# A change to a kernel

A Trainium2 kernel in Tile for eight cores. Each change is traced through the code before it is run; then its result is given, and at the end why.

## The inputs

From the reference program:

~~~python
kernel_name = 'mk_adaln_d1_jaxref_r4_555c22'
~~~

The reference program's inputs, by name, type and shape, before any split over the cores:

~~~text
L0_attn_x: bfloat16 [4, 512, 512]
L0_attn_Wq: bfloat16 [512, 2048]
L0_attn_bq: bfloat16 [2048]
L0_attn_Wk: bfloat16 [512, 2048]
L0_attn_bk: bfloat16 [2048]
L0_attn_Wv: bfloat16 [512, 2048]
L0_attn_bv: bfloat16 [2048]
L0_attn_Wo: bfloat16 [2048, 512]
L0_attn_bo: bfloat16 [512]
L0_ffn_gate_weight: bfloat16 [8, 512]
L0_ffn_w_gate: bfloat16 [8, 352, 512]
L0_ffn_w_up: bfloat16 [8, 352, 512]
L0_ffn_w_down: bfloat16 [8, 512, 352]
L0_ffn_sw_gate: bfloat16 [704, 512]
L0_ffn_sw_up: bfloat16 [704, 512]
L0_ffn_sw_down: bfloat16 [512, 704]
L0_c: bfloat16 [4, 512]
L0_wmod: bfloat16 [512, 3072]
~~~

## The kernel

This version passes the check below. Lines that stand in the diff are not repeated here, as marked.

~~~python
# ... lines 1 to 5 stand in the diff
ACT = mybir.ActivationFunctionType
ALU = mybir.AluOpType
# ... lines 8 to 19 stand in the diff
        "L0_ffn_sw_gate": (MESH, None),
        "L0_ffn_sw_up": (MESH, None),
        "L0_ffn_sw_down": (None, MESH),
    }
def kernel(tc, ins, outs):
    nc = tc.nc
    out = outs[0]
    P = 128
    x_d = ins["L0_attn_x"]
    wq_d, wk_d, wv_d, wo_d = (ins["L0_attn_" + k] for k in ("Wq", "Wk", "Wv", "Wo"))
    bq_d, bk_d, bv_d, bo_d = (ins["L0_attn_" + k] for k in ("bq", "bk", "bv", "bo"))
    gw_d = ins["L0_ffn_gate_weight"]
# ... lines 32 to 37 stand in the diff
        per = pool("per")
        gu = per.tile([P, 8, 2, 4, 440], BF, name="gu")
        wd = per.tile([P, 8, 3, 512], BF, name="wd")
        wdr = pool("drm", space=bass.MemoryType.DRAM).tile([8, 56, 512], BF, name="wdr")
        wdc = per.tile([112, 4, 512], BF, name="wdc")
        ident = per.tile([P, P], BF, name="ident")
        identf = per.tile([P, P], F32, name="identf")
        maskb = per.tile([P, 256], BF, name="maskb")
        x2 = per.tile([P, 2, 512], F32, name="x2")
        gab = per.tile([P, 512], F32, name="gab")
        gbb = per.tile([P, 512], F32, name="gbb")
        modc = per.tile([P, 16], F32, name="modc")
        gwT = per.tile([P, 4, 8], BF, name="gwT")
# ... lines 51 to 99 stand in the diff
                gwr = e.tile([8, 512], BF, name="gwr")
                nc.scalar.dma_start(out=gwr[:], in_=gw_d[:, :])
# ... lines 102 to 108 stand in the diff
                for ib in range(2):
                    nc.sync.dma_start(out=xp[:, ib, :], in_=xr[ib][:, bass.ds(j8_s, 8), :])
                nc.gpsimd.memset(identf[:], 0.0)
                nc.gpsimd.affine_select(out=identf[:], in_=identf[:], compare_op=ALU.not_equal, fill=1.0, base=0,
                                        pattern=[[-1, P]], channel_multiplier=1)
                nc.vector.tensor_copy(ident[:], identf[:])
                it = e.tile([P, 1], I32, name="it")
                it2 = e.tile([P, 1], I32, name="it2")
                nc.gpsimd.iota(it[:], pattern=[[0, 1]], base=0, channel_multiplier=1)
                nc.vector.tensor_scalar(out=it2[:], in0=it[:], scalar1=3, scalar2=3, op0=ALU.arith_shift_right, op1=ALU.logical_shift_left)
                tf = e.tile([P, 2], F32, name="tf")
                nc.vector.tensor_tensor(out=it2[:], in0=it2[:], in1=it[:], op=ALU.add)
                nc.vector.tensor_copy(tf[:, 0:1], it2[:])
# ... lines 122 to 128 stand in the diff
                nc.vector.memset(epst[:], -0.5)
                cf = e.tile([P, 4], F32, name="cf")
                ce = e.tile([P, 4], F32, name="ce")
                nc.vector.tensor_copy(cf[:], cT[:])
                nc.scalar.activation(ce[:], cf[:], ACT.Exp, scale=-1.0)
                nc.vector.tensor_scalar(out=ce[:], in0=ce[:], scalar1=1.0, scalar2=None, op0=ALU.add)
                nc.vector.reciprocal(ce[:], ce[:])
                nc.vector.tensor_mul(cf[:], cf[:], ce[:])
                sc2 = e.tile([P, 4, 2], BF, name="sc2")
                nc.vector.tensor_copy(sc2[:, :, 0], cf[:])
# ... lines 139 to 224 stand in the diff
                        tp = pt.tile([P, 2, 512], BF, name="tp2", tag="tp")
# ... lines 226 to 232 stand in the diff
                        else:
                            nc.scalar.copy(mgu[:, a, hc:hc + 2, :], tp[:, :, 0:440])
                for n in range(4):
                    w = 128 if n < 3 else 56
                    tp = pt.tile([P, 512], BF, name="tp3", tag="tp")
                    for z in range(4):
                        nc.tensor.transpose(tp[0:w, z * P:(z + 1) * P], rawd[:, z, n * P:n * P + w], ident[:])
                    if n < 3:
# ... lines 241 to 279 stand in the diff
                for ib in range(2):
                    nc.gpsimd.tensor_tensor(out=xg[:, ib, :], in0=t0[:], in1=xp[:, ib, :], op=ALU.add)
                bvf = L.tile([P, 16], F32, name="bvf")
                nc.vector.tensor_copy(bvf[:], bvc[:])
                oT = L.tile([P, 16, 256], BF, name="oT")
                for pr in range(8):
                    nm = sp.tile([P, 2, 2], F32, name="nm", tag="nm")
                    sm = sp.tile([P, 2, 2], F32, name="sm", tag="sm")
# ... lines 288 to 301 stand in the diff
                    p0 = pe_.tile([P, 2, 256], BF, name="p0", tag="p0")
                    p1 = pe_.tile([P, 2, 512], BF, name="p1", tag="p1")
                    for z in range(2):
                        nc.vector.tensor_reduce(out=nm[:, 1, z:z + 1], in_=s1[z][:], axis=AX.X, op=ALU.max, negate=True)
                        nc.scalar.activation(p0[:, z, :], s0[:, z, :], ACT.Exp, bias=nm[:, 0, z:z + 1], accum_out=sm[:, 0, z:z + 1])
                        nc.scalar.activation(p1[:, z, :], s1[z][:], ACT.Exp, bias=nm[:, 1, z:z + 1], accum_out=sm[:, 1, z:z + 1])
                    nc.vector.reciprocal(rs[:], sm[:])
                    dg = pe_.tile([P, 2, 2, P], BF, name="dg", tag="dg")
                    for ib in range(2):
                        for z in range(2):
                            nc.gpsimd.tensor_scalar(out=dg[:, ib, z, :], in0=ident[:], scalar1=rs[:, ib, z:z + 1], scalar2=None, op0=ALU.mult)
                    tb = ptb.tile([P, 2, 2, P], F32, name="tb", tag="tb")
                    tbs = pe_.tile([P, 2, 2, P], BF, name="tbs", tag="tbs")
                    o = po.tile([P, 2, 256], F32, name="o", tag="o")
                    tas = []
                    for z in range(2):
                        ta = pta.tile([P, 2, 2, P], F32, name="ta", tag="ta")
                        for sb in range(2):
                            nc.tensor.matmul(ta[:, sb, 0, :], lhsT=p0[:, z, sb * P:(sb + 1) * P], rhs=dg[:, 0, z, :], start=True, stop=True)
                            nc.tensor.matmul(ta[:, sb, 1, :], lhsT=p1[:, z, sb * P:(sb + 1) * P], rhs=dg[:, 1, z, :], start=True, stop=True)
                            nc.tensor.matmul(tb[:, z, sb, :], lhsT=p1[:, z, (2 + sb) * P:(3 + sb) * P], rhs=dg[:, 1, z, :], start=True, stop=True)
                        ts_ = pe_.tile([P, 2, 256], BF, name="tas", tag="tas")
                        nc.vector.tensor_copy(ts_[:], ta[:].rearrange("p a b t -> p a (b t)"))
                        tas.append(ts_)
                    nc.scalar.copy(tbs[:], tb[:])
# ... lines 327 to 341 stand in the diff
            g1 = ppool("g1", bufs=4)
            pg = ppool("pg", bufs=4, space=bass.MemoryType.PSUM)
            py = ppool("py", bufs=1, space=bass.MemoryType.PSUM)
            px = ppool("px", bufs=2, space=bass.MemoryType.PSUM)
            guc = F.tile([P, 4, 2, 4, 2, 56], BF, name="guc")
            for r in range(8):
                nc.gpsimd.tensor_copy(guc[:, r // 2, :, :, r % 2, :], gu[:, r, :, :, 384:440])
            stats = F.tile([P, 2, 6], F32, name="st2")
            mv = F.tile([P, 2, 2], F32, name="mv2")
            rstd = F.tile([P, 2], F32, name="rstd2")
            mh = F.tile([P, 1], F32, name="mh")
            nc.vector.memset(mh[:], -0.5)
            xn = F.tile([P, 2, 512], BF, name="xn2")
            h2 = F.tile([P, 4, 256], BF, name="h2")
            for ib in range(2):
                nc.vector.bn_stats(out=stats[:, ib, :], in_=x2[:, ib, :])
                nc.vector.bn_aggr(out=mv[:, ib, :], in_=stats[:, ib, :])
            nc.vector.tensor_scalar(out=rstd[:], in0=mv[:, :, 1], scalar1=1e-5, scalar2=None, op0=ALU.add)
            nc.gpsimd.tensor_tensor(out=rstd[:], in0=rstd[:], in1=mh[:].to_broadcast([P, 2]), op=ALU.pow)
            for ib in range(2):
                nc.vector.tensor_scalar(out=xn[:, ib, :], in0=x2[:, ib, :], scalar1=mv[:, ib, 0:1], scalar2=rstd[:, ib:ib + 1],
                                        op0=ALU.subtract, op1=ALU.mult)
            for hc in range(4):
                tp = px.tile([P, 256], BF, name="tph", tag="px")
                for ib in range(2):
                    nc.tensor.transpose(tp[:, ib * P:(ib + 1) * P], xn[:, ib, hc * P:(hc + 1) * P], ident[:])
                nc.scalar.activation(h2[:, hc, :], tp[:], ACT.Identity, bias=modc[:, 8 + hc:9 + hc], scale=modc[:, 12 + hc:13 + hc])
            lg = px.tile([P, 2, 8], F32, name="lg", tag="px")
            for ib in range(2):
                for k in range(4):
                    nc.tensor.matmul(lg[:, ib, :], lhsT=h2[:, k, ib * P:(ib + 1) * P], rhs=gwT[:, k, :], start=(k == 0), stop=(k == 3))
            pr_ = F.tile([P, 2, 8], F32, name="prb")
            nmx = F.tile([P, 2], F32, name="nmx")
            zs = F.tile([P, 2], F32, name="zs")
            top = F.tile([P, 2, 8], F32, name="top8")
            sel = F.tile([P, 2, 8], F32, name="sel")
            cw = F.tile([P, 2, 8], BF, name="cw")
            nc.vector.tensor_reduce(out=nmx[:], in_=lg[:], axis=AX.X, op=ALU.max, negate=True)
            for ib in range(2):
                nc.scalar.activation(pr_[:, ib, :], lg[:, ib, :], ACT.Exp, bias=nmx[:, ib:ib + 1], accum_out=zs[:, ib:ib + 1])
            nc.vector.reciprocal(zs[:], zs[:])
            for ib in range(2):
                nc.vector.tensor_scalar(out=pr_[:, ib, :], in0=pr_[:, ib, :], scalar1=zs[:, ib:ib + 1], scalar2=None, op0=ALU.mult)
                nc.vector.max(out=top[:, ib, :], in_=pr_[:, ib, :])
                nc.vector.scalar_tensor_tensor(out=sel[:, ib, :], in0=pr_[:, ib, :], scalar=top[:, ib, 1:2], in1=pr_[:, ib, :],
                                               op0=ALU.is_ge, op1=ALU.mult)
            nc.vector.tensor_tensor(out=zs[:], in0=top[:, :, 0], in1=top[:, :, 1], op=ALU.add)
            nc.vector.tensor_scalar(out=zs[:], in0=zs[:], scalar1=1e-20, scalar2=None, op0=ALU.add)
            nc.vector.reciprocal(zs[:], zs[:])
            for ib in range(2):
                nc.vector.tensor_scalar(out=cw[:, ib, :], in0=sel[:, ib, :], scalar1=zs[:, ib:ib + 1], scalar2=None, op0=ALU.mult)
            cwb = F.tile([P, 8, 256], BF, name="cwb")
            for e_ in range(8):
                cps = px.tile([P, 256], F32, name="cps", tag="px")
                for ib in range(2):
                    nc.tensor.matmul(cps[:, ib * P:(ib + 1) * P], lhsT=cw[:, ib, e_:e_ + 1].to_broadcast([P, P]), rhs=ident[:], start=True, stop=True)
                nc.vector.tensor_copy(cwb[:, e_, :], cps[:])
            y = [py.tile([P, 512], F32, name="y%d" % ib) for ib in range(2)]
            chunks = [(r, k) for r in range(8) for k in range(3)] + [(a, 3) for a in range(4)]
            for idx, (r, k) in enumerate(chunks):
                M = 128 if k < 3 else 112
                ps = pg.tile([P, 2, 256], F32, name="gup", tag="gup")
                for a in range(2):
                    for hc in range(4):
                        if k < 3:
                            w = gu[:, r, a, hc, k * P:(k + 1) * P]
                        else:
                            w = guc[:, r, a, hc].rearrange("p a b -> p (a b)")
                        nc.tensor.matmul(ps[0:M, a, :], lhsT=w, rhs=h2[:, hc, :], start=(hc == 0), stop=(hc == 3))
                s = g1.tile([P, 256], BF, name="sil", tag="sil")
                nc.scalar.activation(s[0:M, :], ps[0:M, 0, :], ACT.Silu)
                g = g1.tile([P, 256], BF, name="gg", tag="gg")
                nc.vector.tensor_tensor(out=g[0:M, :], in0=ps[0:M, 1, :], in1=s[0:M, :], op=ALU.mult)
                if k < 3:
                    n = 128 if k < 2 else 96
                    nc.gpsimd.tensor_tensor(out=g[0:n, :], in0=g[0:n, :], in1=cwb[0:n, r, :], op=ALU.mult)
                for ib in range(2):
                    rhs = wd[:, r, k, :] if k < 3 else wdc[:, r, :]
                    nc.tensor.matmul(y[ib][:], lhsT=g[0:M, ib * P:(ib + 1) * P], rhs=rhs, start=(idx == 0), stop=(idx == len(chunks) - 1))
            ob = F.tile([P, 2, 512], BF, name="ob")
            rec = F.tile([P, 8, 2, 512], BF, name="rec")
            tmp = F.tile([P, 2, 512], F32, name="tmpo")
# ... lines 424 to 433 stand in the diff
                    eng = nc.sync if (r % 2) else nc.scalar
                    eng.dma_start(out=ov[r // 2, ib, :, r % 2], in_=rec[:, r, ib, :])
~~~

## The check

Each version is built for the chip and then run in the instruction-level simulator with its race detector on. The run must end, and the outputs must be finite and agree with the reference within bounds. A version can fail by a data race, a semaphore race, a deadlock, NaN or inf, wrong values, a read of memory that it has not written, or a refusal by the build. The simulator fills memory that was never written with NaN and refuses most reads of bytes that still belong to an earlier tile. Tile gives a tile its slot at its first write; tiles of one tag take their slots in the order in which the code first writes them, while other ready work may be reordered; a deadlock over slots is found when the kernel is built.

## Change 1, to the kernel above

~~~diff
--- before.py
+++ after.py
@@ -1,5 +1,6 @@
 import concourse.bass as bass
 from concourse import mybir
+from concourse.libnrt import PhysicalAddress, get_dma_mask_from_physical, logical_to_physical_core_id
 BF = mybir.dt.bfloat16
 F32 = mybir.dt.float32
 I32 = mybir.dt.int32
@@ -8,12 +9,20 @@
 AX = mybir.AxisListType
 ALL = [list(range(8))]
 MESH = ("core_a", "core_b", "hbm")
+def route(arm, rank):
+    lg = arm.logical - arm.logical % 8 + rank
+    phys = logical_to_physical_core_id(lg, arm.node_id_4, trn_type="TRN2")
+    pa = PhysicalAddress.from_phys(phys, node_id=arm.node_id_4)
+    return dict(pid=pa.pnc, routing_id=pa.rid, dma_engine_mask=get_dma_mask_from_physical(arm.pa.phys, phys))
 def input_shard_spec():
     return {
         "L0_attn_x": (("core_a", "core_b"), None, None),
         "L0_c": (("core_a", "core_b"), None),
         "L0_attn_Wq": (None, "hbm"),
         "L0_attn_bq": ("hbm",),
+        "L0_attn_Wk": (None, "hbm"),
+        "L0_attn_bk": ("hbm",),
+        "L0_attn_Wv": (None, "hbm"),
         "L0_ffn_w_gate": (MESH, None, None),
         "L0_ffn_w_up": (MESH, None, None),
         "L0_ffn_w_down": (MESH, None, None),
@@ -32,6 +41,7 @@
     wmod_d, c_d = ins["L0_wmod"], ins["L0_c"]
     pid_s = nc.sync.partition_id()
     pid_v = nc.vector.partition_id()
+    pid_g = nc.gpsimd.partition_id()
     from contextlib import ExitStack
     with ExitStack() as top:
         pool = lambda name, bufs=1, **k: top.enter_context(tc.tile_pool(name=name, bufs=bufs, **k))
@@ -51,49 +61,54 @@
         with ExitStack() as att:
             apool = lambda name, bufs=1, **k: att.enter_context(tc.tile_pool(name=name, bufs=bufs, **k))
             ap = apool("ap")
-            kT = ap.tile([P, 16, 512], BF, name="kT")
-            vv = ap.tile([P, 4, 2048], BF, name="vv")
+            kT = ap.tile([P, 8, 512], BF, name="kT")
+            vv = ap.tile([P, 4, 1024], BF, name="vv")
+            kTp = ap.tile([P, 8, 512], BF, name="kTp")
+            vvp = ap.tile([P, 4, 1024], BF, name="vvp")
             qT = ap.tile([P, 16, 32, 8], BF, name="qT")
             xp = ap.tile([P, 2, 512], BF, name="xp")
             bqc = ap.tile([P, 8], BF, name="bqc")
-            bkc = ap.tile([P, 16], BF, name="bkc")
+            bkc = ap.tile([P, 8], BF, name="bkc")
             bvc = ap.tile([P, 16], BF, name="bvc")
             bob = ap.tile([P, 512], BF, name="bob")
             with ExitStack() as ph1:
                 ppool = lambda name, bufs=1, **k: ph1.enter_context(tc.tile_pool(name=name, bufs=bufs, **k))
                 e = ppool("early")
-                wp = ppool("wstream", bufs=3)
+                b4 = ppool("b4", bufs=5)
+                mgu = e.tile([P, 2, 4, 440], BF, name="mgu")
+                md = e.tile([P, 3, 512], BF, name="md")
+                mdr = e.tile([56, 512], BF, name="mdr")
                 pp = ppool("pproj", bufs=4, space=bass.MemoryType.PSUM)
                 pt = ppool("ptr", bufs=3, space=bass.MemoryType.PSUM)
                 pm = ppool("pmod", bufs=1, space=bass.MemoryType.PSUM)
-                xs = e.tile([P, 4, 512], BF, name="xs")
+                xs = b4.tile([P, 4, 512], BF, name="xs", tag="b4")
                 nc.sync.dma_start(out=xs[:], in_=x_d[0].rearrange("(n p) d -> p n d", p=P))
                 cT = e.tile([P, 4], BF, name="cT")
                 with nc.allow_non_contiguous_dma(reason="small"):
                     nc.scalar.dma_start(out=cT[:], in_=c_d[0].rearrange("(n p) -> p n", p=P))
-                wm = []
                 wmv = wmod_d.rearrange("(n p) f -> p n f", p=P)
-                for g in range(6):
-                    w = wp.tile([P, 4, 512], BF, name="wm%d" % g, tag="wm", bufs=2)
-                    wm.append(w)
-                for g in (0, 1):
-                    nc.scalar.dma_start(out=wm[g][:], in_=wmv[:, :, g * 512:(g + 1) * 512])
+                raws = []
+                def load_raw(a):
+                    wr, ws = ins["L0_ffn_" + ("w_gate", "w_up")[a]], ins["L0_ffn_" + ("sw_gate", "sw_up")[a]]
+                    raw = b4.tile([P, 4, 512], BF, name="raw%d" % a, tag="b4")
+                    raws.append(raw)
+                    nc.scalar.dma_start(out=raw[:, 0:2, :], in_=wr[0, 0:256].rearrange("(n p) h -> p n h", p=P))
+                    nc.scalar.dma_start(out=raw[0:96, 2, :], in_=wr[0, 256:352])
+                    nc.scalar.dma_start(out=raw[96:128, 2, :], in_=ws[0:32])
+                    nc.scalar.dma_start(out=raw[0:56, 3, :], in_=ws[32:88])
+                def load_wm(g):
+                    w = b4.tile([P, 4, 512], BF, name="wm%d" % g, tag="b4")
+                    nc.sync.dma_start(out=w[:], in_=wmv[:, :, g * 512:(g + 1) * 512])
+                    return w
+                load_raw(0)
+                wm0 = load_wm(0)
+                wm1 = load_wm(1)
+                wk = e.tile([P, 4, 1024], BF, name="wk")
+                wv = e.tile([P, 4, 1024], BF, name="wv")
                 wq = e.tile([P, 4, 1024], BF, name="wq")
-                wkv = []
-                for i in range(8):
-                    w = wp.tile([P, 4, 512], BF, name="wkv%d" % i, tag="wkv", bufs=3)
-                    wkv.append(w)
-                    srcw = (wk_d, wv_d)[i // 4]
-                    nc.sync.dma_start(out=w[:], in_=srcw.rearrange("(n p) f -> p n f", p=P)[:, :, (i % 4) * 512:(i % 4 + 1) * 512])
-                    if i == 1:
-                        nc.sync.dma_start(out=wq[:], in_=wq_d.rearrange("(n p) f -> p n f", p=P))
-                raw = e.tile([P, 2, 4, 512], BF, name="raw")
-                for a, (wr, ws) in enumerate((("w_gate", "sw_gate"), ("w_up", "sw_up"))):
-                    wr, ws = ins["L0_ffn_" + wr], ins["L0_ffn_" + ws]
-                    nc.scalar.dma_start(out=raw[:, a, 0:2, :], in_=wr[0, 0:256].rearrange("(n p) h -> p n h", p=P))
-                    nc.scalar.dma_start(out=raw[0:96, a, 2, :], in_=wr[0, 256:352])
-                    nc.scalar.dma_start(out=raw[96:128, a, 2, :], in_=ws[0:32])
-                    nc.scalar.dma_start(out=raw[0:56, a, 3, :], in_=ws[32:88])
+                for w, d in ((wk, wk_d), (wv, wv_d), (wq, wq_d)):
+                    nc.sync.dma_start(out=w[:], in_=d.rearrange("(n p) f -> p n f", p=P))
+                load_raw(1)
                 rawd = e.tile([P, 4, 440], BF, name="rawd")
                 nc.scalar.dma_start(out=rawd[:, :, 0:352], in_=ins["L0_ffn_w_down"][0].rearrange("(n p) f -> p n f", p=P))
                 nc.scalar.dma_start(out=rawd[:, :, 352:440], in_=ins["L0_ffn_sw_down"].rearrange("(n p) f -> p n f", p=P))
@@ -102,7 +117,8 @@
                 with nc.allow_non_contiguous_dma(reason="small"):
                     nc.scalar.dma_start(out=bqc[:], in_=bq_d.rearrange("(n p) -> p n", p=P))
                     nc.scalar.dma_start(out=bkc[:], in_=bk_d.rearrange("(n p) -> p n", p=P))
-                    nc.scalar.dma_start(out=bvc[:], in_=bv_d.rearrange("(n p) -> p n", p=P))
+                    nc.sync.dma_start(out=bvc[:, 0:8], in_=bv_d.rearrange("(z n p) -> z p n", p=P, z=2)[bass.ds(pid_s % 2, 1)].squeeze(0))
+                    nc.sync.dma_start(out=bvc[:, 8:16], in_=bv_d.rearrange("(z n p) -> z p n", p=P, z=2)[bass.ds(1 - pid_s % 2, 1)].squeeze(0))
                 nc.scalar.dma_start(out=bob[:], in_=bo_d.rearrange("(o f) -> o f", o=1).to_broadcast([P, 512]))
                 xr = x_d[0].rearrange("(i r z) d -> i r z d", i=2, r=16)
                 j8_s = (pid_s % 2) * 8
@@ -122,7 +138,7 @@
                 nc.vector.tensor_scalar(out=tf[:, 1:2], in0=tf[:, 0:1], scalar1=8.0, scalar2=None, op0=ALU.add)
                 tj = e.tile([P, 1], F32, name="tj")
                 nc.vector.tensor_copy(tj[:], tf[:, bass.ds(pid_v % 2, 1)])
-                si = e.tile([P, 256], F32, name="si")
+                si = e.tile([P, 256], BF, name="si", tag="sg")
                 nc.gpsimd.iota(si[:], pattern=[[1, 256]], base=0, channel_multiplier=0, allow_small_or_imprecise_dtypes=True)
                 nc.vector.tensor_scalar(out=maskb[:], in0=si[:], scalar1=tj[:], scalar2=-1e30, op0=ALU.is_gt, op1=ALU.mult)
                 epst = e.tile([P, 1], F32, name="epst")
@@ -139,86 +155,6 @@
                 nc.vector.tensor_sub(sc2[:, :, 1], cf[:], sc2[:, :, 0])
                 scb = e.tile([P, 4, 2, P], BF, name="scb")
                 nc.gpsimd.tensor_copy(scb[:], sc2[:].unsqueeze(3).to_broadcast([P, 4, 2, P]))
-                stats = e.tile([P, 4, 6], F32, name="stats")
-                mv = e.tile([P, 4, 2], F32, name="mv")
-                rstd = e.tile([P, 4], F32, name="rstd")
-                xn = e.tile([P, 4, 512], BF, name="xn")
-                for n in range(4):
-                    nc.vector.bn_stats(out=stats[:, n, :], in_=xs[:, n, :])
-                    nc.vector.bn_aggr(out=mv[:, n, :], in_=stats[:, n, :])
-                nc.vector.tensor_scalar(out=rstd[:], in0=mv[:, :, 1], scalar1=1e-5, scalar2=None, op0=ALU.add)
-                nc.gpsimd.tensor_tensor(out=rstd[:], in0=rstd[:], in1=epst[:].to_broadcast([P, 4]), op=ALU.pow)
-                for n in range(4):
-                    nc.vector.tensor_scalar(out=xn[:, n, :], in0=xs[:, n, :], scalar1=mv[:, n, 0:1], scalar2=rstd[:, n:n + 1],
-                                            op0=ALU.subtract, op1=ALU.mult)
-                for g in (2, 3, 4, 5):
-                    nc.scalar.dma_start(out=wm[g][:], in_=wmv[:, :, g * 512:(g + 1) * 512])
-                def mod_cols(g, slot, plus1):
-                    ps = pm.tile([P, 4, 2], F32, name="pmc", tag="pmod")
-                    for m in range(4):
-                        for k in range(4):
-                            nc.tensor.matmul(ps[:, m, :], lhsT=wm[g][:, k, m * P:(m + 1) * P], rhs=sc2[:, k, :],
-                                             start=(k == 0), stop=(k == 3))
-                    tmp = e.tile([P, 4], F32, name="modt%d" % g)
-                    nc.vector.tensor_copy(tmp[:], ps[:, :, 0])
-                    nc.vector.scalar_tensor_tensor(out=modc[:, slot * 4:slot * 4 + 4], in0=ps[:, :, 1], scalar=plus1, in1=tmp[:],
-                                                   op0=ALU.add, op1=ALU.add)
-                mod_cols(0, 0, 0.0)
-                mod_cols(1, 1, 1.0)
-                def mod_rows(g, dst):
-                    ps = pm.tile([P, 512], F32, name="pmr", tag="pmod")
-                    for k in range(4):
-                        for q in range(2):
-                            nc.tensor.matmul(ps[:], lhsT=scb[:, k, q, :], rhs=wm[g][:, k, :], start=(k == 0 and q == 0), stop=(k == 3 and q == 1))
-                    sg = e.tile([P, 512], F32, name="sg", tag="sg")
-                    nc.vector.tensor_scalar(out=sg[:], in0=ps[:], scalar1=0.0, scalar2=2.0, op0=ALU.is_ge, op1=ALU.mult)
-                    ab = e.tile([P, 512], F32, name="ab", tag="ab")
-                    nc.scalar.activation(ab[:], ps[:], ACT.Abs)
-                    nc.vector.tensor_scalar(out=ab[:], in0=ab[:], scalar1=0.25, scalar2=None, op0=ALU.max)
-                    nc.vector.scalar_tensor_tensor(out=dst[:], in0=sg[:], scalar=-1.0, in1=ab[:], op0=ALU.add, op1=ALU.mult)
-                hT = e.tile([P, 4, 512], BF, name="hT")
-                for hc in range(4):
-                    tp = pt.tile([P, 512], BF, name="tp", tag="tp")
-                    for n in range(4):
-                        nc.tensor.transpose(tp[:, n * P:(n + 1) * P], xn[:, n, hc * P:(hc + 1) * P], ident[:])
-                    nc.scalar.activation(hT[:, hc, :], tp[:], ACT.Identity, bias=modc[:, hc:hc + 1], scale=modc[:, 4 + hc:5 + hc])
-                sc = 1.0 / (128.0 ** 0.5)
-                def k_heads(i):
-                    for hl in range(8):
-                        h = i * 8 + hl
-                        ps = pp.tile([P, 512], F32, name="pk", tag="pp")
-                        for k in range(4):
-                            nc.tensor.matmul(ps[:], lhsT=wkv[h // 4][:, k, (h % 4) * P:(h % 4 + 1) * P], rhs=hT[:, k, :], start=(k == 0), stop=(k == 3))
-                        if h % 2:
-                            nc.vector.tensor_scalar(out=kT[:, h, :], in0=ps[:], scalar1=bkc[:, h:h + 1], scalar2=None, op0=ALU.add)
-                        else:
-                            nc.scalar.activation(kT[:, h, :], ps[:], ACT.Identity, bias=bkf[:, h:h + 1])
-                bkf = e.tile([P, 16], F32, name="bkf")
-                nc.vector.tensor_copy(bkf[:], bkc[:])
-                bqf = e.tile([P, 8], F32, name="bqf")
-                nc.vector.tensor_copy(bqf[:], bqc[:])
-                k_heads(0)
-                for cb in range(8):
-                    ps = pp.tile([P, 512], F32, name="pq", tag="pp")
-                    for k in range(4):
-                        nc.tensor.matmul(ps[:], lhsT=wq[:, k, cb * P:(cb + 1) * P], rhs=hT[:, k, :], start=(k == 0), stop=(k == 3))
-                    nc.vector.tensor_scalar(out=qT[:, :, :, cb], in0=ps[:].rearrange("p (a b) -> p a b", a=16), scalar1=bqf[:, cb:cb + 1],
-                                            scalar2=sc, op0=ALU.add, op1=ALU.mult)
-                k_heads(1)
-                for i in range(2):
-                    for cc in range(2):
-                        for n in range(4):
-                            ps = pp.tile([P, 512], F32, name="pv", tag="pp")
-                            for k in range(4):
-                                nc.tensor.matmul(ps[:], lhsT=hT[:, k, n * P:(n + 1) * P], rhs=wkv[4 + 2 * i + cc][:, k, :], start=(k == 0), stop=(k == 3))
-                            dst = vv[:, n, i * 1024 + cc * 512:i * 1024 + (cc + 1) * 512]
-                            if n % 2:
-                                nc.vector.tensor_copy(dst, ps[:])
-                            else:
-                                nc.scalar.copy(dst, ps[:])
-                mgu = e.tile([P, 2, 4, 440], BF, name="mgu")
-                md = e.tile([P, 3, 512], BF, name="md")
-                mdr = e.tile([56, 512], BF, name="mdr")
                 kk = 0
                 for a in range(2):
                     for hc in range(0, 4, 2):
@@ -226,7 +162,7 @@
                         for z in range(2):
                             for n in range(4):
                                 w = 128 if n < 3 else 56
-                                nc.tensor.transpose(tp[:, z, n * P:n * P + w], raw[0:w, a, n, (hc + z) * P:(hc + z + 1) * P], ident[0:w, 0:w])
+                                nc.tensor.transpose(tp[:, z, n * P:n * P + w], raws[a][0:w, n, (hc + z) * P:(hc + z + 1) * P], ident[0:w, 0:w])
                         kk += 1
                         if kk % 2:
                             nc.vector.tensor_copy(mgu[:, a, hc:hc + 2, :], tp[:, :, 0:440])
@@ -241,39 +177,120 @@
                         nc.vector.tensor_copy(md[:, n, :], tp[:])
                     else:
                         nc.scalar.copy(mdr[:], tp[0:56, :])
-                with tc.collective(replica_groups=ALL, shared_outs=[gu[:], wd[:], wdr[:]], sems=3) as cc:
-                    s0, s1, s2 = cc.sems
-                    i0 = cc.remote_dma_broadcast_einops(gu[:].rearrange("p r a k f -> p r (a k f)"), mgu[:].rearrange("p a k f -> p (a k f)"), remote_sem=s0, repeat="R p f -> S p R f")
-                    i1 = cc.remote_dma_broadcast_einops(wd[:].rearrange("p r a f -> p r (a f)"), md[:].rearrange("p a f -> p (a f)"), remote_sem=s1, repeat="R p f -> S p R f")
-                    i2 = cc.remote_dma_broadcast_einops(wdr[:], mdr[:], remote_sem=s2, repeat="R p f -> S R p f")
-                    cc.wait_inc(s0, i0, acquire=[gu[:]])
-                    cc.wait_inc(s1, i1, acquire=[wd[:]])
-                    cc.wait_inc(s2, i2, acquire=[wdr[:]])
+                cx = ph1.enter_context(tc.collective(replica_groups=ALL, shared_outs=[gu[:], wd[:], wdr[:], kTp[:], vvp[:]], sems=5))
+                if True:
+                    s0, s1, s2, s3, s4 = cx.sems
+                    i0 = cx.remote_dma_broadcast_einops(gu[:].rearrange("p r a k f -> p r (a k f)"), mgu[:].rearrange("p a k f -> p (a k f)"), remote_sem=s0, repeat="R p f -> S p R f")
+                    i1 = cx.remote_dma_broadcast_einops(wd[:].rearrange("p r a f -> p r (a f)"), md[:].rearrange("p a f -> p (a f)"), remote_sem=s1, repeat="R p f -> S p R f")
+                    i2 = cx.remote_dma_broadcast_einops(wdr[:], mdr[:], remote_sem=s2, repeat="R p f -> S R p f")
+                    cx.wait_inc(s0, i0, acquire=[gu[:]])
+                    cx.wait_inc(s1, i1, acquire=[wd[:]])
+                    cx.wait_inc(s2, i2, acquire=[wdr[:]])
                 for q in range(2):
                     nc.sync.dma_start(out=wdc[q * 56:(q + 1) * 56, :, :], in_=wdr[:].rearrange("(a b) p f -> b p a f", b=2)[q])
+                stats = e.tile([P, 4, 6], F32, name="stats")
+                mv = e.tile([P, 4, 2], F32, name="mv")
+                rstd = e.tile([P, 4], F32, name="rstd")
+                xn = b4.tile([P, 4, 512], BF, name="xn", tag="b4")
+                for n in range(4):
+                    nc.vector.bn_stats(out=stats[:, n, :], in_=xs[:, n, :])
+                    nc.vector.bn_aggr(out=mv[:, n, :], in_=stats[:, n, :])
+                nc.vector.tensor_scalar(out=rstd[:], in0=mv[:, :, 1], scalar1=1e-5, scalar2=None, op0=ALU.add)
+                nc.gpsimd.tensor_tensor(out=rstd[:], in0=rstd[:], in1=epst[:].to_broadcast([P, 4]), op=ALU.pow)
+                for n in range(4):
+                    nc.vector.tensor_scalar(out=xn[:, n, :], in0=xs[:, n, :], scalar1=mv[:, n, 0:1], scalar2=rstd[:, n:n + 1],
+                                            op0=ALU.subtract, op1=ALU.mult)
+                def mod_cols(w, slot, plus1):
+                    ps = pm.tile([P, 4, 2], F32, name="pmc", tag="pmod")
+                    for m in range(4):
+                        for k in range(4):
+                            nc.tensor.matmul(ps[:, m, :], lhsT=w[:, k, m * P:(m + 1) * P], rhs=sc2[:, k, :],
+                                             start=(k == 0), stop=(k == 3))
+                    tmp = e.tile([P, 4], F32, name="modt%d" % slot)
+                    nc.vector.tensor_copy(tmp[:], ps[:, :, 0])
+                    nc.vector.scalar_tensor_tensor(out=modc[:, slot * 4:slot * 4 + 4], in0=ps[:, :, 1], scalar=plus1, in1=tmp[:],
+                                                   op0=ALU.add, op1=ALU.add)
+                mod_cols(wm0, 0, 0.0)
+                mod_cols(wm1, 1, 1.0)
+                def mod_rows(w, dst):
+                    ps = pm.tile([P, 512], F32, name="pmr", tag="pmod")
+                    for k in range(4):
+                        for q in range(2):
+                            nc.tensor.matmul(ps[:], lhsT=scb[:, k, q, :], rhs=w[:, k, :], start=(k == 0 and q == 0), stop=(k == 3 and q == 1))
+                    sg = e.tile([P, 512], F32, name="sg", tag="sg")
+                    nc.vector.tensor_scalar(out=sg[:], in0=ps[:], scalar1=0.0, scalar2=2.0, op0=ALU.is_ge, op1=ALU.mult)
+                    nc.scalar.activation(dst[:], ps[:], ACT.Abs)
+                    nc.vector.tensor_scalar(out=dst[:], in0=dst[:], scalar1=0.25, scalar2=None, op0=ALU.max)
+                    nc.vector.scalar_tensor_tensor(out=dst[:], in0=sg[:], scalar=-1.0, in1=dst[:], op0=ALU.add, op1=ALU.mult)
+                hT = e.tile([P, 4, 512], BF, name="hT")
+                for hc in range(4):
+                    tp = pt.tile([P, 512], BF, name="tp", tag="tp")
+                    for n in range(4):
+                        nc.tensor.transpose(tp[:, n * P:(n + 1) * P], xn[:, n, hc * P:(hc + 1) * P], ident[:])
+                    nc.scalar.activation(hT[:, hc, :], tp[:], ACT.Identity, bias=modc[:, hc:hc + 1], scale=modc[:, 4 + hc:5 + hc])
+                hTr = e.tile([P, 4, 512], BF, name="hTr")
+                jg = pid_g % 2
+                nc.gpsimd.tensor_copy(hTr[:, :, 0:256], hT[:, :, bass.ds(jg * 256, 256)])
+                nc.gpsimd.tensor_copy(hTr[:, :, 256:512], hT[:, :, bass.ds(256 - jg * 256, 256)])
+                sc = 1.0 / (128.0 ** 0.5)
+                bkf = e.tile([P, 8], F32, name="bkf")
+                nc.vector.tensor_copy(bkf[:], bkc[:])
+                bqf = e.tile([P, 8], F32, name="bqf")
+                nc.vector.tensor_copy(bqf[:], bqc[:])
+                for h in range(8):
+                    ps = pp.tile([P, 512], F32, name="pk", tag="pp")
+                    for k in range(4):
+                        nc.tensor.matmul(ps[:], lhsT=wk[:, k, h * P:(h + 1) * P], rhs=hT[:, k, :], start=(k == 0), stop=(k == 3))
+                    if h % 2:
+                        nc.vector.tensor_scalar(out=kT[:, h, :], in0=ps[:], scalar1=bkf[:, h:h + 1], scalar2=None, op0=ALU.add)
+                    else:
+                        nc.scalar.activation(kT[:, h, :], ps[:], ACT.Identity, bias=bkf[:, h:h + 1])
+                for n in range(4):
+                    for cc in range(2):
+                        ps = pp.tile([P, 512], F32, name="pv", tag="pp")
+                        for k in range(4):
+                            nc.tensor.matmul(ps[:], lhsT=hT[:, k, n * P:(n + 1) * P], rhs=wv[:, k, cc * 512:(cc + 1) * 512], start=(k == 0), stop=(k == 3))
+                        dst = vv[:, n, cc * 512:(cc + 1) * 512]
+                        if cc:
+                            nc.vector.tensor_copy(dst, ps[:])
+                        else:
+                            nc.scalar.copy(dst, ps[:])
+                if True:
+                    for arm in tc.SwitchCoreId([mybir.EngineType.Pool]):
+                        to = route(arm, (arm.logical % 8) ^ 1)
+                        cx.remote_dma(kTp[:].rearrange("p a b -> p (a b)"), kT[:].rearrange("p a b -> p (a b)"), remote_sem=s3, **to)
+                        cx.remote_dma(vvp[:].rearrange("p a b -> p (a b)"), vv[:].rearrange("p a b -> p (a b)"), remote_sem=s4, **to)
+                        n = bin(to["dma_engine_mask"]).count("1")
+                        cx.wait_inc(s3, n, acquire=[kTp[:]])
+                        cx.wait_inc(s4, n, acquire=[vvp[:]])
+                for cb in range(8):
+                    ps = pp.tile([P, 512], F32, name="pq", tag="pp")
+                    for k in range(4):
+                        nc.tensor.matmul(ps[:], lhsT=wq[:, k, cb * P:(cb + 1) * P], rhs=hTr[:, k, :], start=(k == 0), stop=(k == 3))
+                    nc.vector.tensor_scalar(out=qT[:, :, :, cb], in0=ps[:].rearrange("p (a b) -> p a b", a=16), scalar1=bqf[:, cb:cb + 1],
+                                            scalar2=sc, op0=ALU.add, op1=ALU.mult)
                 tp = pt.tile([P, 4, 8], BF, name="tpg", tag="tp")
                 for k in range(4):
                     nc.tensor.transpose(tp[:, k, :], gwr[:, k * P:(k + 1) * P], ident[0:8, 0:8])
                 nc.vector.tensor_copy(gwT[:], tp[:])
-                mod_rows(2, gab)
-                mod_cols(3, 2, 0.0)
-                mod_cols(4, 3, 1.0)
-                mod_rows(5, gbb)
+                mod_rows(load_wm(2), gab)
+                mod_cols(load_wm(3), 2, 0.0)
+                mod_cols(load_wm(4), 3, 1.0)
+                mod_rows(load_wm(5), gbb)
             with ExitStack() as ph2:
                 ppool = lambda name, bufs=1, **k: ph2.enter_context(tc.tile_pool(name=name, bufs=bufs, reuse_waits="tile", **k))
                 L = ppool("late")
                 sp = ppool("small", bufs=4)
                 pe_ = ppool("pexp", bufs=3)
-                ps1 = ppool("ps1", bufs=2, space=bass.MemoryType.PSUM)
+                ps1 = ppool("ps1", bufs=3, space=bass.MemoryType.PSUM)
                 ps0 = ppool("ps0", bufs=1, space=bass.MemoryType.PSUM)
                 pta = ppool("pta", bufs=2, space=bass.MemoryType.PSUM)
                 ptb = ppool("ptb", bufs=1, space=bass.MemoryType.PSUM)
                 po = ppool("po", bufs=1, space=bass.MemoryType.PSUM)
                 wo = L.tile([P, 16, 512], BF, name="wo")
-                nc.sync.dma_start(out=wo[:], in_=wo_d.rearrange("(n p) f -> p n f", p=P))
-                wos = L.tile([P, 16, 512], BF, name="wos")
-                for h in range(16):
-                    nc.gpsimd.tensor_tensor(out=wos[:, h, :], in0=wo[:, h, :], in1=gab[:], op=ALU.mult)
+                wov = wo_d.rearrange("(z n p) f -> z p n f", p=P, z=2)
+                nc.sync.dma_start(out=wo[:, 0:8, :], in_=wov[bass.ds(pid_s % 2, 1)].squeeze(0))
+                nc.sync.dma_start(out=wo[:, 8:16, :], in_=wov[bass.ds(1 - pid_s % 2, 1)].squeeze(0))
                 xg = L.tile([P, 2, 512], F32, name="xg")
                 t0 = L.tile([P, 512], F32, name="t0")
                 nc.gpsimd.tensor_tensor(out=t0[:], in0=bob[:], in1=gab[:], op=ALU.mult)
@@ -288,14 +305,15 @@
                     rs = sp.tile([P, 2, 2], F32, name="rs", tag="rs")
                     s0 = ps0.tile([P, 2, 256], F32, name="s0", tag="s0")
                     s1 = []
+                    kk_, vv_ = (kT, vv) if pr < 4 else (kTp, vvp)
                     for z in range(2):
                         h = pr * 2 + z
                         q0 = qT[:, h, 0:16, :].rearrange("p a b -> p (a b)")
                         q1 = qT[:, h, 16:32, :].rearrange("p a b -> p (a b)")
-                        nc.tensor.matmul(s0[:, z, :], lhsT=q0, rhs=kT[:, h, 0:256], start=True, stop=False)
+                        nc.tensor.matmul(s0[:, z, :], lhsT=q0, rhs=kk_[:, h % 8, 0:256], start=True, stop=False)
                         nc.tensor.matmul(s0[:, z, :], lhsT=ident[:], rhs=maskb[:], start=False, stop=True)
                         st = ps1.tile([P, 512], F32, name="s1", tag="s1")
-                        nc.tensor.matmul(st[:], lhsT=q1, rhs=kT[:, h, :], start=True, stop=False)
+                        nc.tensor.matmul(st[:], lhsT=q1, rhs=kk_[:, h % 8, :], start=True, stop=False)
                         nc.tensor.matmul(st[:, 256:512], lhsT=ident[:], rhs=maskb[:], start=False, stop=True)
                         s1.append(st)
                     nc.vector.tensor_reduce(out=nm[:, 0, :], in_=s0[:], axis=AX.X, op=ALU.max, negate=True)
@@ -327,15 +345,16 @@
                     for z in range(2):
                         h = pr * 2 + z
                         for sb in range(2):
-                            nc.tensor.matmul(o[:, z, :], lhsT=vv[:, sb, h * P:(h + 1) * P], rhs=tas[z][:, sb, :], start=(sb == 0), stop=False)
+                            nc.tensor.matmul(o[:, z, :], lhsT=vv_[:, sb, (h % 8) * P:(h % 8 + 1) * P], rhs=tas[z][:, sb, :], start=(sb == 0), stop=False)
                         for sb in range(2):
-                            nc.tensor.matmul(o[:, z, P:256], lhsT=vv[:, 2 + sb, h * P:(h + 1) * P], rhs=tbs[:, z, sb, :], start=False, stop=(sb == 1))
+                            nc.tensor.matmul(o[:, z, P:256], lhsT=vv_[:, 2 + sb, (h % 8) * P:(h % 8 + 1) * P], rhs=tbs[:, z, sb, :], start=False, stop=(sb == 1))
                         nc.scalar.activation(oT[:, h, :], o[:, z, :], ACT.Identity, bias=bvf[:, h:h + 1])
                 for ib in range(2):
                     acc = ps1.tile([P, 512], F32, name="acc", tag="s1")
                     for h in range(16):
-                        nc.tensor.matmul(acc[:], lhsT=oT[:, h, ib * P:(ib + 1) * P], rhs=wos[:, h, :], start=(h == 0), stop=(h == 15))
-                    nc.vector.tensor_tensor(out=x2[:, ib, :], in0=acc[:], in1=xg[:, ib, :], op=ALU.add)
+                        nc.tensor.matmul(acc[:], lhsT=oT[:, h, ib * P:(ib + 1) * P], rhs=wo[:, h, :], start=(h == 0), stop=(h == 15))
+                    nc.vector.tensor_tensor(out=x2[:, ib, :], in0=acc[:], in1=gab[:], op=ALU.mult)
+                    nc.vector.tensor_tensor(out=x2[:, ib, :], in0=x2[:, ib, :], in1=xg[:, ib, :], op=ALU.add)
         with ExitStack() as ph3:
             ppool = lambda name, bufs=1, **k: ph3.enter_context(tc.tile_pool(name=name, bufs=bufs, reuse_waits="tile", **k))
             F = ppool("ffn")
@@ -424,10 +443,18 @@
             for ib in range(2):
                 nc.vector.tensor_tensor(out=tmp[:, ib, :], in0=y[ib][:], in1=gbb[:], op=ALU.mult)
                 nc.vector.tensor_tensor(out=ob[:, ib, :], in0=tmp[:, ib, :], in1=x2[:, ib, :], op=ALU.add)
+            rv = rec[:].rearrange("p r a f -> p r (a f)")
             with tc.collective(replica_groups=ALL, shared_outs=[rec[:]], sems=1) as cc:
-                (s0,) = cc.sems
-                i0 = cc.remote_dma_broadcast_einops(rec[:].rearrange("p r a f -> p r (a f)"), ob[:].rearrange("p a f -> p (a f)"), remote_sem=s0, repeat="R p f -> S p R f")
-                cc.wait_inc(s0, i0, acquire=[rec[:]])
+                for arm in tc.SwitchCoreId([mybir.EngineType.Pool]):
+                    me = arm.logical % 8
+                    to = route(arm, 0)
+                    cc.remote_dma(rv[:, me, :], ob[:].rearrange("p a f -> p (a f)"), remote_sem=cc.sems[0], **to)
+                    if me == 0:
+                        n = 0
+                        for r in range(8):
+                            phys = [logical_to_physical_core_id(arm.logical + q, arm.node_id_4, trn_type="TRN2") for q in (r, 0)]
+                            n += bin(get_dma_mask_from_physical(*phys)).count("1")
+                        cc.wait_inc(cc.sems[0], n, acquire=[rec[:]])
             ov = out.rearrange("b (i r j c) h -> b i r j c h", i=2, r=16, j=2)
             for r in range(8):
                 for ib in range(2):
~~~

### Trace

1. Hunks in order.
 - Import and `route`: builds peer routing arguments.
 - Shard spec: Wk, bk and Wv become "hbm" halves.
 - `pid_g`: a Pool register.
 - `kT`, `vv` shrink to 8 heads; `kTp`, `vvp` appear; `bkc` is `[P, 8]`.
 - Pool `b4`, bufs=5, one tag for `xs`, `raw0/1`, `wm0..5`, `xn`; `wk`, `wv`, `wq` sit in `e`.
 - `bvc` and `wo` load in own-half-first order; `si` becomes BF under tag "sg".
 - FFN weight transposes and broadcast move ahead of the layer norm; collective `cx` has 5 semaphores.
 - `hTr`, local K/V and a pair exchange are added; `wm2..5` load late.
 - Phase 2: `ps1` bufs=3, `wos` removed, `gab` applied after the sum.
 - Last collective: the broadcast into `rec` becomes sends to rank 0 only.

2. Head order. Core j = pid % 2 holds K/V heads 8j..8j+7 as local 0..7. `q0 = qT[:, h, 0:16, :]` takes head h from 32 tokens of the query matrix, so local head 0 must use tokens from 256j. `hTr[:, :, 0:256]` copies `hT[:, :, bass.ds(jg * 256, 256)]`: j=1 gives 256..511 first, then `256 - jg * 256` = 0..255. For pr=0, h=0 and 1 use `kT`; for pr=4, h=8 uses `kTp[:, 0]`; for pr=7, h=15 uses `kTp[:, 7]`. `bvc` and `wo` are permuted alike by `pid_s % 2` and `1 - pid_s % 2`. Rank^1 shares the batch, because x is split over core_a and core_b only. Closed.

3. Slots of `b4`. First writes come in the order xs, raw0, wm0, wm1, raw1, which fills all five. Can `xn`, which reads `xs`, get a slot? The raw transposes stand before `xn` in the code and need only `ident`; they end the last reads of raw0 and raw1. With slots drawn from a free pool, `xn` takes one of these. wm2..wm5 then use the other raw slot, `xs` after the `xn` writes, and wm0/wm1 after `mod_cols`. No cycle follows.

4. SBUF in phase 1, bytes per partition, small tiles at 32.
 - `per`: 56320+24576+4096+256+512+512+4096+2048+2048+64+64 = 94592.
 - `ap`: 4·8192+8192+2048+1024+96 = 44128.
 - `e`: 7040+3072+1024 (`mgu`, `md`, `mdr`), 24576 (three weights), 3520, 1024, 2048 (sg), 2048 (`scb`), 8192 (`hT`, `hTr`), 640 small = 53184.
 - `b4`: 20480.
 The total is 212384. The Trainium skill's page on SBUF gives about 208 KiB, 212992 bytes. It fits by a few hundred bytes, so a little uncertainty stays.

5. PSUM. Phase 1 has 4+3+1 = 8 banks. Phase 2 has 3+1+2+1+1 = 8, each tile at most 2 KiB. Both fit exactly.

6. `si` in BF holds 0..255, exact in eight significand bits. Its reader `maskb` precedes any `sg` write. Raw rows 56..127 of chunk 3 are unwritten, but the read is `raws[a][0:w, n, ...]` with w=56 there. Closed.

7. `mod_rows` writes Abs into `dst`, then max, then multiplies in place. It has the same values as the removed `ab`. In the output projection `acc * gab` reads one PSUM operand and one SBUF operand; scaling columns after the sum equals scaling `wo`. Closed.

8. Pair exchange. Each arm issues both `remote_dma` calls on Pool, then `cx.wait_inc(s3, n, ...)` and the one on s4. Sending precedes waiting on both members, so they cannot block each other. Could Pool be stuck earlier? Its waits on s0..s2 need every core's `mgu`, `md` and `mdr`, which depend only on local loads and transposes. The count `n` comes from the mask toward the peer, while the arrivals use the peer's mask; the two counts agree if masks are symmetric in size, which the printed lines do not show. `kTp` and `vvp` are in `shared_outs` and acquired before phase 2 reads them.

9. Last collective, rank by rank. On every arm `to = route(arm, 0)`, and the send writes `rv[:, me, :]` at rank 0. Rank 0 therefore receives slices 0..7, including its own. Its wait sums eight mask counts from (r, 0), then acquires `rec`. Rank 0's `rec` is complete.

10. Who writes `rec` on rank 1? The former line `cc.remote_dma_broadcast_einops(rec[:]...` reached all ranks, and `cc.wait_inc(s0, i0, acquire=[rec[:]])` stood on all. Now rank 1 sends its `ob` to rank 0; no rank routes to 1, and no local instruction writes its `rec`. The wait stands under `if me == 0`.

11. Does rank 1 still read `rec`? After the collective comes `for r in range(8)`, `for ib in range(2)`, then `eng.dma_start(out=ov[r // 2, ib, :, r % 2], in_=rec[:, r, ib, :])`. No condition on the core stands between. First trip: r=0, ib=0 on the scalar queue reads `rec[:, 0, 0, :]`; middle: r=4, ib=0; last: r=7, ib=1 on sync. On ranks 1 to 7 all sixteen DMAs read bytes that the tile never received. `rec` is a phase 3 tile of 16 KiB, whose space was earlier attention space or untouched, so the bytes are another tile's data or the NaN fill.

12. Could that read be harmless? If only rank 0's output were compared, the values would not matter, but the check also names a read of memory not written and of bytes that belong to an earlier tile. Which ranks' outputs are compared is not shown. The read happens on seven ranks on every schedule.

13. Weighing. Head order, slots, PSUM and the pair exchange trace clean; the SBUF total is tight but fits. The fault met is the unconditional read of `rec` on ranks 1 to 7 after the broadcast became a gather to rank 0. The forecast is a refusal of that read as unwritten or stale memory; the main doubt is whether those seven ranks' unwritten source is examined at all.

Verdict before the run: it reads memory that it has not written, or goes out of bounds (chance of passing: 42 in 100).

### Result

The version read memory that it had not written, or went out of bounds.

~~~text
concourse.bass_interp.WorkerFailure: Worker process crashed during simulation: 3 (exit code 1), 4 (exit code 1)
Worker 3 raised RuntimeError: Attempt to read data for sbuf tensor rec_3796 (id: 217) accessed memory that's potentially conflicting with
- kTp_122 (line 66, id: 19)
(The other workers' errors are in this exception's `raised`, and on stderr.)
~~~

## Trying a fix

Steps 10 and 11 found it: worker 3 reads rec_3796, to which only rank 0 receives data, over bytes last held by kTp_122. Every rank still stores all slices, so the repair must supply rec everywhere; a rank guard would leave seven outputs unwritten.

~~~diff
--- before.py
+++ after.py
@@ -446,14 +446,7 @@
             rv = rec[:].rearrange("p r a f -> p r (a f)")
             with tc.collective(replica_groups=ALL, shared_outs=[rec[:]], sems=1) as cc:
-                for arm in tc.SwitchCoreId([mybir.EngineType.Pool]):
-                    me = arm.logical % 8
-                    to = route(arm, 0)
-                    cc.remote_dma(rv[:, me, :], ob[:].rearrange("p a f -> p (a f)"), remote_sem=cc.sems[0], **to)
-                    if me == 0:
-                        n = 0
-                        for r in range(8):
-                            phys = [logical_to_physical_core_id(arm.logical + q, arm.node_id_4, trn_type="TRN2") for q in (r, 0)]
-                            n += bin(get_dma_mask_from_physical(*phys)).count("1")
-                        cc.wait_inc(cc.sems[0], n, acquire=[rec[:]])
+                (s0,) = cc.sems
+                i0 = cc.remote_dma_broadcast_einops(rv, ob[:].rearrange("p a f -> p (a f)"), remote_sem=s0, repeat="R p f -> S p R f")
+                cc.wait_inc(s0, i0, acquire=[rec[:]])
             ov = out.rearrange("b (i r j c) h -> b i r j c h", i=2, r=16, j=2)
             for r in range(8):
~~~

Each rank again receives eight slices of rec, and its acquire makes the sixteen stores wait for the announced count. The tiles and the space total stay as they were, and the broadcast form passed before the change. The remaining risk is a fault that the crash hid: the pair exchange's counts from the peer mask, or a wrong value from the reordered heads. The printed code shows neither, so a pass is likely. Chance of passing: 82 in 100.

The patched version passed the check.

The pass, which was not on a chip, confirms that a filled `rec` ends the refused read. The patch cures the fault but gives up the gather to rank 0. "The repair must supply rec everywhere" is too strong: as step 12 notes, which outputs are compared is not shown. Letting only rank 0 run the store loop would also end the read and keep the gather. The seven outputs that this leaves unwritten are not shown to matter.

## Why change 1 failed

The rule that decides is the check's own: the simulator refuses most reads of bytes that still belong to an earlier tile, and it refused this one. Before the change, the broadcast into `rec` filled it on every rank, and `acquire=[rec[:]]` held the stores until it had arrived.

On a chip (not run) ranks 1 to 7 would copy stale bytes into their `out`. Whether that spoils the result depends on whether those outputs are used, which the printed lines do not say.

The trace in hindsight. The forecast was right, and for the real cause: steps 10 and 11 decided it by finding no writer of `rec` on rank 1 and no condition on the loop.

Step 8 is partly false: "Its waits on s0..s2 need every core's `mgu`" and "Sending precedes waiting" treat `wait_inc` as a Pool wait. As called here, it only declares a count and holds no engine; later accesses to the acquired buffers wait. At the last collective only rank 0's arm declares a count. The stores after the join wait for the largest count over the arms, and the join pads the semaphore on ranks 1 to 7 up to it. So those ranks reach the read without receiving data, instead of hanging.

The other numbers recount: 94592+44128+53184+20480 = 212384, and eight banks in each phase. Step 13 left open whether the seven ranks' source is examined; the message settles that it is. The build settles that the total fits, and the patched version's pass settles the pair exchange's count in the simulator. Step 8 rightly left the mask symmetry open. Step 2 is false in one detail: `q0` takes 16 of head h's 32 tokens, and `q1` takes the other 16; its offset of 256j still holds.

To carry over. When a broadcast to all ranks becomes a gather to one, list every later read of the receive buffer and check that each runs only on the rank that receives; a wait declared in one arm does not fill the buffer on the others.
